# A change to a kernel

A Trainium2 kernel in raw Bass. Each change is traced through the code before it is run; then its result is given, and at the end why.

## The inputs

The reference program's inputs, by name, type and shape:

~~~text
x: float32 [4, 512, 512]
itok_BxS_13_99985: int32 [4, 512]
ctx_2048: float32 [4, 512, 512]
L0_attn_Wq: float32 [512, 512]
L0_attn_Wk: float32 [512, 512]
L0_attn_Wv: float32 [512, 512]
L0_attn_Wo: float32 [512, 512]
L0_ffn_w_gate: float32 [512, 2048]
L0_ffn_w_up: float32 [512, 2048]
L0_ffn_w_down: float32 [2048, 512]
~~~

## The kernel

This version passes the check below. Parts that the changes do not touch are left out, as marked.

~~~python
from contextlib import ExitStack
import concourse.bass as bass
from concourse import mybir
F32 = mybir.dt.float32
F32R = mybir.dt.float32r
BF16 = mybir.dt.bfloat16
F16 = mybir.dt.float16
I32 = mybir.dt.int32
ALU = mybir.AluOpType
ACT = mybir.ActivationFunctionType
AX = mybir.AxisListType
P = 128
# ... lines 13 to 15 left out
def wait_apart(eng, passed, waits):
    for sem, value in waits:
        eng.wait_ge(sem, value)
    eng.sem_inc(passed, 1)
def matmul3(pe, out, a, b, steps, first=0, last=None):
    chain = [(k, i, j) for k in range(steps) for i, j in ((0, 0), (0, 1), (1, 0))]
    last = len(chain) if last is None else last
    for n in range(first, last):
# ... lines 24 to 30 stand in the diff
    HD = D // HEADS
    SLOTS = P // HD
    HPT = P // HD
# ... lines 34 to 37 left out
    RP = 4
    scale = 1.0 / float(T) ** 0.5
    wh, wl = w_split
    with ExitStack() as ctx:
        def sb(name, shape, dt):
            return ctx.enter_context(nc.sbuf_tensor(name, shape, dt))
        def sem(name):
            return ctx.enter_context(nc.semaphore(name))
        x_turned = x_raw[:, :].rearrange("p (k t) -> p k t", k=KT)
        x_res = x_raw[:, :].rearrange("p (r d) -> p r d", r=NB)
        x_hl = [sb("x_hi", [P, KT, T], F32R), sb("x_lo", [P, KT, T], F32R)]
# ... lines 49 to 73 left out
        x1 = [sb(f"x1_{i}", [P, D], F32) for i in range(2)]
# ... lines 75 to 77 left out
        ln = LayerNorm(nc, ctx, "ln1", D)
        bank = [ctx.enter_context(nc.psum_tensor(f"bank{i}", [P, 512], F32)) for i in range(8)]
        S, TP, OB, PJ = bank[0:3], bank[3:5], bank[5:7], bank[7]
        VB, SF, OT, WB = bank[0:4], (bank[3], bank[5], bank[6]), bank[5:7], (bank[4], bank[7])
        SR, TR, OR = len(S), len(TP), len(OB)
# ... lines 83 to 85 left out
        s_xh = sem("s_xh")
        s_xl = sem("s_xl")
# ... lines 88 to 112 left out
        s_ot = sem("s_ot")
        s_oth = sem("s_oth")
        s_otl = sem("s_otl")
# ... lines 116 to 122 stand in the diff
                  8: (38, 2), 9: (45, 2), 10: (52, 2), 11: (59, 3)}
        pieces = {}
        for g, (first, n) in starts.items():
            for i in range(0, 3 * KT, n):
                pieces[first + i // n] = (g, i, i + n)
        split_at = {first + 3 * KT // n: g for g, (first, n) in starts.items()}
# ... lines 129 to 134 left out
        def norm_heads(eng, side, b, m):
            per_batch = (NM - 1, 1)[side]
            n = (b * per_batch + (m if side == 0 else 0)) * 5
            hs = slice(m * HPT, (m + 1) * HPT)
            count = [0]
            def link(ins):
                count[0] += 1
                ins.then_inc(s_t[side], 1)
                eng.wait_ge(s_t[side], n + count[0])
            eng.wait_ge(s_e, b * UPB + (m + 1) * UPM)
            eng.wait_ge(s_c, b * NM + m + 1)
            eng.wait_ge(s_oe, b * NM + m + 1)
# ... lines 147 to 158 left out
            ins = eng.tensor_tensor(o_raw[:, :, hs, :], o_raw[:, :, hs, :],
# ... lines 160 to 162 left out
        PRIMED = 1
        block = ctx.enter_context(nc.Block())
        @block.gpsimd
        def _(pool):
            pool.sem_inc(s_scattered, PRIMED)
            pool.memset(zero[:, :], 0.0).then_inc(s_const, 1)
            pool.memset(mask[:, :], 1.0).then_inc(s_const, 1)
            ln.start(pool)
            route.start(pool)
            pool.memset(ones_bf[:, :], 1.0).then_inc(s_const, 1)
            pool.memset(minus_one[:, :], -1.0).then_inc(s_const, 1)
            for r in range(NB):
                pool.memset(n_up[:, r, :], float((NB - 1 - r) * P)).then_inc(s_const, 1)
            pool.wait_ge(s_const, 4 + NB)
            pool.affine_select(out=mask[:, T - P:T], in_=mask[:, T - P:T], compare_op=ALU.is_ge, fill=0.0,
                               base=0, pattern=[[-1, P]], channel_multiplier=1).then_inc(s_const, 1)
            pool.wait_ge(s_zero, 16)
            pool.wait_ge(route.s_idx_all, 1)
            with pool.Fori(0, B) as b:
                pool.tensor_copy(idx[:, :], idx_all[:, bass.ds(b * NB, NB)]).then_inc(s_idx, 1)
                for m in range(NM - 1):
                    norm_heads(pool, 0, b, m)
                for n in range(NB + 1):
                    if n < NB:
                        ln.rstd(pool, b * NB + n, n)
                    if n > 0:
                        r = n - 1
                        wait_apart(pool, ln.s_passed[1],
                                   [(s_x1, PRIMED + b * NB + r + 1)] + [(s_idx, b + 1)] * (r == 0))
                        pool.indirect_dma_start(sorted_rows, bass.IndirectOffsetOnAxis(idx[:, r:r + 1], 0),
                                                x1[r % 2][:, :], None).then_inc(s_sc[r % 2], 16)
                wait_apart(pool, s_scattered, [(s_sc[i], (b + 1) * (NB // 2) * 16) for i in range(2)])
        NCONST = 5 + NB
        @block.sync
        def _(sp):
# ... lines 198 to 210 left out
            def batch(b, more):
                if more:
                    wait_apart(sp, s_passed_sp, [(s_xl, (b + 1) * KT)])
                    sp.wait_ge(s_z, PRIMED + b * NB)
                    sp.dma_start(x_turned, x_t[b + 1]).then_inc(s_xraw, 16)
                for g in range(G_AHEAD, 2 * NM):
                    stack_up(b, g)
                sp.wait_ge(s_xl, (b + 1 + more) * KT)
                if not more:
                    sp.wait_ge(s_z, PRIMED + b * NB)
                sp.dma_start(x_res, x_rows[b]).then_inc(s_xres, 16)
                if not more:
                    sp.wait_ge(s_pj, B * 2 * NM)
                    for e in range(len(context.raw)):
                        context.load(sp, e)
# ... lines 226 to 236 stand in the diff
            sp.wait_ge(s_const, NCONST)
            tiles = sorted_rows.rearrange("(t p) d -> p t d", p=P)
            zeros = zero[:, :].unsqueeze(1).broadcast_to([P, sorted_rows.shape[0] // P, D])
            sp.dma_start(tiles, zeros).then_inc(s_zero, 16)
# ... lines 241 to 248 stand in the diff
                m, side = g // 2 % NM, g % 2
                if first == 0:
                    pe.wait_ge(s_xl, (b + 1 + g // (2 * NM)) * KT)
                    pe.wait_ge(s_pjl, b * 2 * NM + g)
                ins = matmul3(pe, PJ[:, :], lambda k, i: (wh, wl)[i][side][:, k, m * P:(m + 1) * P],
                              lambda k, j: x_hl[j][:, k, :], KT, first, last)
                if last == 3 * KT:
                    ins.then_inc(s_pj, 1)
# ... lines 257 to 265 left out
            def transposes(b, u):
                _, _, r = units[u]
# ... lines 268 to 270 left out
                for j in range(r + 1):
                    ins = pe.transpose(TP[u % TR][:, j * P:(j + 1) * P], probs[u % RP][:, j * P:(j + 1) * P],
                                       ident[:, :])
                ins.then_inc(s_T, 1)
            def values(b, u):
# ... lines 276 to 283 left out
                for n, (j, half, part) in enumerate(chain):
                    p = (pt_hi, pt_lo)[half][u % RP][:, j * P:(j + 1) * P]
                    ins = pe.matmul(out, p, v3[:, j, part, c:c + HD], start=(n == 0), stop=(n == len(chain) - 1))
# ... lines 287 to 290 left out
            def v_sums(b):
                pe.wait_ge(s_v2, (b + 1) * NB)
                for n in range(NB - 1):
                    for part in range(3):
                        ins = pe.matmul(SF[n][:, :], ones_bf[:, :], v3[:, NB - 1 - n, part, :],
                                        start=(part == 0), stop=(part == 2))
                    ins.then_inc(s_sf, 1)
            def turn_heads(b, r):
# ... lines 299 to 303 left out
                for k in range(KT):
                    ins = pe.transpose(OT[r % 2][:, k * P:(k + 1) * P],
# ... lines 306 to 348 left out
        def _(act):
            def split_proj(b, g):
# ... lines 351 to 353 left out
                act.activation(qk_hl[side][0][:, :], PJ[:, :], ACT.Copy,
                               scale=(scale if side == 0 else 1.0)).then_inc(s_pjh, 1)
# ... lines 356 to 363 left out
            def hi(b, u):
                _, _, r = units[u]
# ... lines 366 to 431 left out
        def _(dve):
# ... lines 433 to 458 left out
            def lo(b, u):
                _, _, r = units[u]
                dve.wait_ge(s_hi, b * UPB + u + 1)
                dve.tensor_tensor(pt_lo[u % RP][:, 0:cols(r)], TP[u % TR][:, 0:cols(r)],
                                  pt_hi[u % RP][:, 0:cols(r)], ALU.subtract).then_inc(s_lo, 1)
# ... lines 464 to 477 left out
            def v_above(b):
                for n in range(NB - 1):
# ... lines 480 to 483 left out
                    else:
                        dve.wait_ge(s_sfe, b * (NB - 1) + n)
                        dve.tensor_tensor(v_tail[:, r, :], SF[n][:, :], v_tail[:, r + 1, :],
                                          ALU.add).then_inc(s_sfe, 1)
# ... lines 488 to 494 left out
            def add_x(b, r):
                dve.wait_ge(s_wo, b * NB + r + 1)
                dve.wait_ge(s_xres, (b + 1) * 16)
                dve.wait_ge(s_x1, PRIMED + b * NB + max(r - 1, 0))
# ... lines 499 to 505 stand in the diff
                    dve.wait_ge(s_sc[r % 2], (b * (NB // 2) + r // 2) * 16)
                ln.scale(dve, z[r % 2], x1[r % 2], b * NB + r, r, s_x1)
            def batch(b, more):
                for u in range(-AHEAD_MAX, UPB - AHEAD_LO):
                    if u + AHEAD_MAX < UPB:
                        maxima(b, u + AHEAD_MAX)
                    if u + AHEAD_LO >= 0:
                        lo(b, u + AHEAD_LO)
# ... lines 514 to 532 left out
                if not more:
                    dve.wait_ge(s_vp, B * NB)
# ... lines 535 to 548 left out
class LayerNorm:
    def __init__(self, nc, ctx, name, D, ring=4):
        self.D = D
        sb = lambda n, shape: ctx.enter_context(nc.sbuf_tensor(f"{name}_{n}", shape, F32))
        self.stats = sb("stats", [P, ring, 6])
        self.mv = sb("mv", [P, ring, 2])
        self.var = sb("var", [P, ring, 1])
        self.r = sb("r", [P, ring, 1])
        self.half = sb("half", [P, 1])
        self.s_half = ctx.enter_context(nc.semaphore(f"{name}_s_half"))
        self.s_passed = [ctx.enter_context(nc.semaphore(f"{name}_s_passed{i}")) for i in range(2)]
        self.s_st = ctx.enter_context(nc.semaphore(f"{name}_s_stats"))
        self.s_mv = ctx.enter_context(nc.semaphore(f"{name}_s_mv"))
        self.s_ve = ctx.enter_context(nc.semaphore(f"{name}_s_ve"))
        self.s_r = ctx.enter_context(nc.semaphore(f"{name}_s_r"))
    def start(self, pool):
        pool.memset(self.half[:, :], -0.5).then_inc(self.s_half, 1)
    def statistics(self, dve, z, s_z, z_count, n, i):
        dve.wait_ge(s_z, z_count)
        dve.bn_stats(self.stats[:, i, :], z[:, :]).then_inc(self.s_st, 1)
        wait_apart(dve, self.s_passed[0], [(self.s_st, n + 1)])
        dve.bn_aggr(self.mv[:, i, :], self.stats[:, i, :]).then_inc(self.s_mv, 1)
    def scale(self, dve, z, out, n, i, s_out):
        dve.wait_ge(self.s_r, n + 1)
        dve.tensor_scalar(out[:, :], z[:, :], self.mv[:, i, 0:1], self.r[:, i, :], ALU.subtract,
                          ALU.mult).then_inc(s_out, 1)
    def rstd(self, pool, n, i):
        wait_apart(pool, self.s_passed[1], [(self.s_mv, n + 1)])
        pool.tensor_scalar(self.var[:, i, :], self.mv[:, i, 1:2], EPS, None, ALU.add).then_inc(self.s_ve, 1)
        pool.wait_ge(self.s_ve, n + 1)
        pool.tensor_tensor(self.r[:, i, :], self.var[:, i, :], self.half[:, :], ALU.pow).then_inc(self.s_r, 1)
class Route:
    def __init__(self, nc, ctx, tok_src, idx_all, tile_expert, N, E, VOCAB):
        NT = N // P
        NS = NT + E - 1
        self.NT, self.NS, self.E, self.per_expert = NT, NS, E, VOCAB // E
        self.tok_src, self.idx_all, self.tile_expert = tok_src, idx_all, tile_expert
        def sb(name, shape, dt=F32):
            return ctx.enter_context(nc.sbuf_tensor(name, shape, dt))
# ... lines 588 to 592 left out
        self.before = sb("before", [P, P], BF16)
# ... lines 594 to 612 left out
    def load(self, sp):
        sp.dma_start(self.tok[:, :], self.tok_src).then_inc(self.s_tok, 16)
    def start(self, pool):
        pool.memset(self.before[:, :], 1.0).then_inc(self.s_c, 1)
        pool.iota(self.tile_i[:, :], [[P, self.NS]], base=0, channel_multiplier=0).then_inc(self.s_c, 1)
        pool.wait_ge(self.s_c, 2)
        pool.affine_select(out=self.before[:, :], in_=self.before[:, :], compare_op=ALU.is_gt, fill=0.0, base=0,
                           pattern=[[1, P]], channel_multiplier=-1).then_inc(self.s_c, 1)
# ... lines 621 to 625 left out
        pe.matmul(tiles, ones, flat, start=True, stop=True).then_inc(self.s_m, 1)
    def chain(self, dve, inside, tiles):
        E, NT = self.E, self.NT
        ge, onehot, run, total, at, at2, base = self.ge, self.onehot, self.run, self.total, self.at, self.at2, self.base
        inside = inside.rearrange("p (e t) -> p e t", e=E)
        tiles = tiles.rearrange("p (e t) -> p e t", e=E)
        count = [0]
        def step(ins):
            count[0] += 1
            ins.then_inc(self.s_v, 1)
            dve.wait_ge(self.s_v, count[0])
# ... lines 637 to 678 left out
def prepare(nc, w_dram, w_split, ident, x_src, x_turned, s_xraw, D):
    KT = D // P
    wh, wl = w_split
    n_w = len(w_dram)
    with ExitStack() as ctx:
        raw = [ctx.enter_context(nc.sbuf_tensor(f"w_raw{i}", [P, KT, D], F32)) for i in range(n_w)]
# ... lines 685 to 687 left out
        block = ctx.enter_context(nc.Block())
        @block.sync
        def _(sp):
            for i in range(n_w):
                sp.dma_start(raw[i][:, :, :], w_dram[i]).then_inc(s_w[i], 16)
            sp.dma_start(x_turned, x_src).then_inc(s_xraw, 16)
        @block.gpsimd
        def _(pool):
            pool.memset(ident[:, :], 0.0).then_inc(s_id, 1)
            pool.wait_ge(s_id, 1)
            pool.affine_select(out=ident[:, :], in_=ident[:, :], compare_op=ALU.not_equal, fill=1.0, base=0,
                               pattern=[[-1, P]], channel_multiplier=1).then_inc(s_id, 1)
        @block.scalar
        def _(act):
            for i in range(n_w):
                act.wait_ge(s_w[i], 16)
                act.activation(wh[i], raw[i][:, :, :], ACT.Copy).then_inc(s_wh, 1)
        @block.vector
        def _(dve):
            for i in range(n_w):
                dve.wait_ge(s_wh, i + 1)
                dve.tensor_tensor(wl[i], raw[i][:, :, :], wh[i].bitcast(F32), ALU.subtract)
class ContextHalves:
    def __init__(self, nc, ctx, src, raw, hi, lo):
        self.src, self.raw, self.hi, self.lo = src, raw, hi, lo
        self.s_in = [ctx.enter_context(nc.semaphore(f"s_ctx{e}")) for e in range(len(raw))]
        self.s_hi = ctx.enter_context(nc.semaphore("s_mh"))
        self.s_lo = ctx.enter_context(nc.semaphore("s_ml"))
    def load(self, sp, e):
        sp.dma_start(self.raw[e], self.src[e]).then_inc(self.s_in[e], 16)
    def cut_hi(self, act, e):
        act.wait_ge(self.s_in[e], 16)
        act.activation(self.hi[:, e], self.raw[e], ACT.Copy).then_inc(self.s_hi, 1)
# ... lines 721 to 730 stand in the diff
    with ExitStack() as ctx:
        def sb(name, shape, dt=F32):
# ... lines 733 to 799 stand in the diff
                if not isinstance(n, int) or n > 1:
                    pe.wait_ge(s_gl, n - 1)
                for k in range(KT):
                    ins = pe.transpose(GB[i][:, k * P:(k + 1) * P], gu[i][:, k * P:(k + 1) * P], ident[:, :])
                ins.then_inc(s_gT, 1)
            def expert_of(n):
                return pe.value_load(tile_expert[0:1, bass.ds(n, 1)], min_val=0, max_val=E - 1)
# ... lines 807 to 813 stand in the diff
                if not isinstance(n, int) or n > 1:
# ... lines 815 to 827 stand in the diff
            tiles(pe, step)
            last(expert_of(NS - 1), NS - 1, 0)
        @block.scalar
        def _(act):
            def x_hi(n, i):
                act.wait_ge(s_xT, n + 1)
                if not isinstance(n, int) or n > 1:
# ... lines 835 to 850 stand in the diff
                act.activation(gt[0][i][:, :, :].rearrange("p k t -> p (k t)"), GB[i][:, :],
                               ACT.Copy).then_inc(s_gh, 1)
# ... lines 853 to 865 stand in the diff
        def _(dve):
            def lo(dst_hl, banks, i, s_in, s_out, n):
                dve.wait_ge(s_in, n + 1)
# ... lines 869 to 889 stand in the diff
    RING = 4
    def __init__(self, nc, ctx, D, J):
        KT = D // P
        self.raw = [ctx.enter_context(nc.sbuf_tensor(f"fw_raw{i}", [P, D], F32)) for i in range(self.RING)]
        self.gate_up = [[ctx.enter_context(nc.sbuf_tensor(f"{n}_{h}", [P, J, KT, P], F32R)) for h in ("hi", "lo")]
                        for n in ("wg", "wu")]
        self.s_raw = [ctx.enter_context(nc.semaphore(f"s_fraw{i}")) for i in range(self.RING)]
# ... lines 897 to 900 left out
    def load(self, sp, n, i, src):
        if not isinstance(n, int) or n >= self.RING:
            sp.wait_ge(self.s_lo, n - self.RING + 1)
        sp.dma_start(self.raw[i % self.RING][:, :], src).then_inc(self.s_raw[i % self.RING], 16)
    def cut_hi(self, act, n, i, dst):
        act.wait_ge(self.s_raw[i % self.RING], (n - i % self.RING) * (16 // self.RING) + 16)
        act.activation(dst, self.raw[i % self.RING][:, :], ACT.Copy).then_inc(self.s_hi, 1)
# ... lines 908 to 914 stand in the diff
    RW = TW // P
    CH = J * P
    NCH = I // CH
    NR = N // TW
# ... lines 919 to 921 left out
    xt = [b[:, 0:KT * N].rearrange("p (k n) -> p k n", k=KT) for b in big]
    with ExitStack() as ctx:
        def sb(name, shape, dt=F32):
            return ctx.enter_context(nc.sbuf_tensor(name, shape, dt))
        def sem(name):
            return ctx.enter_context(nc.semaphore(name))
        wg, wu = weights.gate_up
        wd = [sb(f"wd_{h}", [P, J, D], F32R) for h in ("hi", "lo")]
        sg = [sb(f"fsg{i}", [P, TW]) for i in range(2)]
        h = [sb(f"h{i}", [P, J, TW]) for i in range(2)]
        mag = sb("mag", [P, J, TW])
# ... lines 933 to 941 stand in the diff
        s_g, s_u, s_sg, s_h = sem("s_fg"), sem("s_fu"), sem("s_fsg"), sem("s_fh")
        s_mag, s_ch, s_hh, s_hl = sem("s_mag"), sem("s_ch"), sem("s_hh"), sem("s_hl")
        s_y, s_acc = sem("s_fy"), sem("s_facc")
        s_x3, s_out = sem("s_x3"), sem("s_fout")
# ... lines 946 to 952 stand in the diff
            body(0, True, False)
# ... lines 954 to 965 stand in the diff
        @block.sync
        def _(sp):
            def body(c, first, last):
                for j in range(J):
                    weights.load(sp, PIECES * c + GUP + j, j, down[c][:, j, :])
                if not last:
                    for i in range(GUP):
                        weights.load(sp, PIECES * (c + 1) + i, i, (gate, up)[i % 2][c + 1, i // 2])
            chunks(sp, body)
            for t in range(N // P):
                sp.wait_ge(s_x3, t + 1)
                sp.dma_start(out_rows[t], x2[:, t, :]).then_inc(s_out, 16)
            sp.wait_ge(s_out, N // P * 16)
# ... lines 979 to 1002 stand in the diff
                    ins = pe.transpose(YB[t % RW][:, k * P:(k + 1) * P], x2[:, t, k * P:(k + 1) * P], ident[:, :])
                ins.then_inc(s_xT, 1)
            def inner(c, v):
                r, j = v // J, v % J
                if isinstance(c, int) and c == 0 and j == 0:
                    pe.wait_ge(s_xTl, (r + 1) * RW)
                n = c * NR * J + v
                for m, (w, banks, s_read, s_done) in enumerate(((wg, GB, s_sg, s_g), (wu, UB, s_h, s_u))):
                    if r == 0:
                        pe.wait_ge(s_pl, PIECES * c + 2 * j + m + 1)
                    if not isinstance(n, int) or n >= 2:
                        pe.wait_ge(s_read, n - 1)
                    matmul3(pe, banks[v % 2][:, :], lambda k, i: w[i][:, j, k, :],
                            lambda k, i: xt[i][:, k, r * TW:(r + 1) * TW], KT).then_inc(s_done, 1)
            def outer(c, r, half=None):
# ... lines 1018 to 1023 stand in the diff
                    matmul3(pe, YB[t][:, :], lambda k, i: hs[i][:, k, t * P:(t + 1) * P],
                            lambda k, i: wd[i][:, k, :], J).then_inc(s_y, 1)
            def body(c, first, last):
                for v in range(NR * J):
                    inner(c, v)
                    if first:
                        if v in turned_at:
                            turn(turned_at[v])
                            turn(turned_at[v] + 1)
                    if v % J == J - 1 and (v > J or not first):
# ... lines 1034 to 1040 left out
        def _(act):
# ... lines 1042 to 1044 left out
            def turned_hi(t):
                act.wait_ge(s_xT, t + 1)
                act.activation(xt[0][:, :, t * P:(t + 1) * P],
                               YB[t % RW][:, :].rearrange("p (k t) -> p k t", k=KT), ACT.Copy).then_inc(s_xTh, 1)
# ... lines 1049 to 1054 left out
            def magnitudes(c, r, half=None):
# ... lines 1056 to 1060 left out
                act.activation(mag[:, :, tw], h[r % 2][:, :, tw], ACT.Abs).then_inc(s_mag, 1)
            def kept_hi(c, r, half=None):
# ... lines 1063 to 1065 left out
                act.wait_ge(s_y, RW * n)
                act.activation(hs[0][:, :, tw], h[r % 2][:, :, tw], ACT.Copy).then_inc(s_hh, 1)
            def body(c, first, last):
                for v in range(NR * J):
                    silu(c, v)
                    if first:
                        if v in turned_at:
                            turned_hi(turned_at[v])
                            turned_hi(turned_at[v] + 1)
                    if v % J == 0 and (v > 0 or not first):
                        kept_hi(*before(c, v, 1))
# ... lines 1077 to 1086 stand in the diff
                    if v > (NR - 1) * J and not last:
                        j = v - (NR - 1) * J - 1
                        for i in (2 * j, 2 * j + 1):
# ... lines 1090 to 1093 left out
            for t in range(RW):
                turned_hi(t)
            chunks(act, body)
            for half in range(2):
                kept_hi(NCH - 1, NR - 1, half)
        @block.vector
# ... lines 1100 to 1116 stand in the diff
                    at = slice(i * P, (i + 1) * P)
                    dve.tensor_tensor(xt[1][:, :, at], YB[i % RW][:, :].rearrange("p (k t) -> p k t", k=KT),
                                      xt[0][:, :, at].bitcast(F32), ALU.subtract).then_inc(s_xTl, 1)
            def product(c, v):
# ... lines 1121 to 1125 left out
                if j == 0 and (not isinstance(rr, int) or rr >= 2):
# ... lines 1127 to 1130 left out
            def compare(c, r, half=None):
                n, tw = c * NR + r + (half or 0), tokens(half)
                dve.wait_ge(s_mag, n + 1)
                for i, at in ((0, 0), (1, 3), (2, 5)):
                    w = J - 1 - i
                    dve.tensor_tensor(beats[:, at:at + w, tw],
                                      mag[:, i:i + 1, tw].broadcast_to([P, w, tw.stop - tw.start]),
                                      mag[:, i + 1:J, tw], ALU.is_ge).then_inc(s_ch, 1)
                dve.wait_ge(s_ch, LINKS * n + 3)
            def choose(c, r, half=None):
# ... lines 1141 to 1153 left out
                for j, (op, least) in enumerate(((ALU.is_ge, 1.5), (ALU.is_ge, 0.5), (ALU.is_le, 0.5),
                                                 (ALU.is_le, 1.5))):
                    ins = dve.scalar_tensor_tensor(out=hr[:, j, tw], in0=wins[:, j, tw], scalar=least,
                                                   in1=hr[:, j, tw], op0=op, op1=ALU.mult)
                    if j > 0:
                        ins.then_inc(s_ch, 1)
            def kept_lo(c, r, half=None):
                n, tw = c * NR + r, tokens(half)
                dve.wait_ge(s_hh, n + 1 + (half or 0))
                dve.wait_ge(s_y, RW * n)
                dve.tensor_tensor(hs[1][:, :, tw], h[r % 2][:, :, tw], hs[0][:, :, tw].bitcast(F32),
                                  ALU.subtract).then_inc(s_hl, 1)
            def add_up(c, r, norm):
                n = c * NR + r
                for t in range(RW):
                    dve.wait_ge(s_y, RW * n + t + 1)
                    rows = x2[:, r * RW + t, :]
                    dve.tensor_tensor(rows, YB[t][:, :], rows, ALU.add).then_inc(s_acc, 1)
                    if norm:
                        statistics(c, r, t)
            def statistics(c, r, t):
                ln.statistics(dve, x2[:, r * RW + t, :], s_acc, RW * (c * NR + r) + t + 1, r * RW + t, t)
            def norm_rows(r):
                for t in range(RW):
                    rows = x2[:, r * RW + t, :]
                    ln.scale(dve, rows, rows, r * RW + t, t, s_x3)
            def body(c, first, last):
                for v in range(NR * J):
                    product(c, v)
# ... lines 1183 to 1190 stand in the diff
                        add_up(*before(c, v, 2), last and v >= 2 * J)
                    if v % J == 2 and v >= 2 * J and last:
                        norm_rows(v // J - 2)
# ... lines 1194 to 1200 stand in the diff
                        j = v - (NR - 1) * J - 1
                        for i in (2 * j, 2 * j + 1):
                            gate_up_piece(c, i)
# ... lines 1204 to 1211 stand in the diff
            last = (NCH - 1, NR - 1)
            compare(*last, 0)
            choose(*last, 0)
# ... lines 1215 to 1219 left out
            for t in range(RW):
# ... lines 1221 to 1224 left out
def build(nc, x, x_t, tok, ctx_t, wq, wk, wv, wo, gate, up, down, out):
    B, T, D = x.shape
    N = B * T
    E = ctx_t.shape[0]
    I = down.shape[0]
    VOCAB = 25000
    KT = D // P
    NB = T // P
    NS = N // P + E - 1
# ... lines 1234 to 1240 stand in the diff
        def sb(name, shape, dt):
            return ctx.enter_context(nc.sbuf_tensor(name, shape, dt))
        def sem(name):
            return ctx.enter_context(nc.semaphore(name))
        ident = sb("ident", [P, P], F32)
        idx_all = sb("idx_all", [P, N // P], I32)
        tile_expert = sb("tile_expert", [P, NS], I32)
        s_xraw = sem("s_xraw")
        big = [sb(f"big_{h}", [P, max(E * KT * D, KT * N)], F32R) for h in ("hi", "lo")]
        with nc.sbuf_tensor("w_qk", [P, 4, KT, D], F32R) as w_qk_tile:
            w_qk = w_qk_tile[:, :, :, :]
        rows_kept = sb("rows_kept", [P, N // P, D], F32)
        hi_lo = [b[:, 0:E * KT * D].rearrange("p (e k n) -> p e k n", e=E, k=KT) for b in (big[1], big[0])]
# ... lines 1254 to 1261 stand in the diff
            w_vo = big[0][:, 0:4 * KT * D].rearrange("p (i k n) -> p i k n", i=4, k=KT)
            w_split = [[w_qk[:, i], w_qk[:, 2 + i], w_vo[:, i], w_vo[:, 2 + i]] for i in range(2)]
            x_t = x_t.rearrange("b (k p) t -> b p k t", p=P)
# ... lines 1265 to 1277 stand in the diff
    import numpy as np
    from concourse import bacc
    from concourse.bass_utils import run_bass_kernel_spmd
# ... lines 1281 to 1305 left out
~~~

## The check

Each version is built for the chip and then run in the instruction-level simulator with its race detector on. The run must end, and the outputs must be finite and agree with the reference within bounds. A version can fail by a data race, a semaphore race, a deadlock, NaN or inf, wrong values, a read of memory that it has not written, or a refusal by the build. The simulator fills memory that was never written with NaN and refuses most reads of bytes that still belong to an earlier tile.

## Change 1, to the kernel above

~~~diff
--- before.py
+++ after.py
@@ -24,7 +24,7 @@
         k, i, j = chain[n]
         ins = pe.matmul(out, a(k, i), b(k, j), start=(n == 0), stop=(n == len(chain) - 1))
     return ins
-def attention(nc, w_split, stacks, ident, idx_all, x_t, x_raw, s_xraw, x_rows, x1_rows,
+def attention(nc, w_split, stacks, ident, idx_all, x_t, x_raw, s_xraw, x_rows,
               sorted_rows, route, context, scratch, B, T, D):
     KT = D // P
     NB = T // P
@@ -116,7 +116,6 @@
         s_wo = sem("s_wo")
         s_z = sem("s_z")
         s_x1 = sem("s_x1")
-        s_x1d = [sem(f"s_x1d{i}") for i in range(2)]
         row_blocks = (2, 3, 1, 0)
         units = [(u // UPM, (u // NB) % HPT, row_blocks[u % NB]) for u in range(UPB)]
         starts = {4: (2, 2), 5: (9, 2), 6: (17, 2), 7: (24, 2),
@@ -226,11 +225,6 @@
                 if more:
                     for g in range(2 * NM, 2 * NM + G_AHEAD):
                         stack_up(b, g)
-                for r in range(NB):
-                    sp.wait_ge(s_x1, PRIMED + b * NB + r + 1)
-                    sp.dma_start(x1_rows[b][:, r, :], x1[r % 2][:, :]).then_inc(s_x1d[r % 2], 16)
-            for i in range(2):
-                sp.sem_inc(s_x1d[i], PRIMED)
             route.load(sp)
             for g in range(G_AHEAD):
                 stack_up(0, g)
@@ -241,8 +235,6 @@
             with sp.Fori(0, B - 1) as b:
                 batch(b, True)
             batch(B - 1, False)
-            for i in range(2):
-                sp.wait_ge(s_x1d[i], PRIMED + B * NB // 2 * 16)
         @block.tensor
         def _(pe):
             def project(b, g, first, last):
@@ -499,7 +491,6 @@
                 dve.tensor_tensor(z[r % 2][:, :], WB[r % 2][:, :], x_res[:, r, :], ALU.add).then_inc(s_z, 1)
                 ln.statistics(dve, z[r % 2], s_z, PRIMED + b * NB + r + 1, b * NB + r, r)
             def norm_rows(b, r):
-                dve.wait_ge(s_x1d[r % 2], PRIMED + (b * (NB // 2) + r // 2) * 16)
                 if r < 2:
                     dve.wait_ge(s_scattered, PRIMED + b)
                 else:
@@ -721,10 +712,11 @@
     def cut_lo(self, dve, e):
         dve.wait_ge(self.s_hi, e + 1)
         dve.tensor_tensor(self.lo[:, e], self.raw[e], self.hi[:, e].bitcast(F32), ALU.subtract).then_inc(self.s_lo, 1)
-def experts(nc, context, ident, tile_expert, sorted_rows, out_rows, weights, ffn_src, x1_in, N, E, D):
+def experts(nc, context, ident, tile_expert, sorted_rows, out_rows, weights, ffn_src, N, E, D):
     KT = D // P
     NS = N // P + E - 1
     RING = weights.RING
+    RR = 4
     m_hl = [context.hi, context.lo]
     src = sorted_rows.rearrange("(t p) d -> t p d", p=P)
     dst = out_rows.rearrange("(t p) d -> t p d", p=P)
@@ -733,67 +725,74 @@
             return ctx.enter_context(nc.sbuf_tensor(name, shape, dt))
         def sem(name):
             return ctx.enter_context(nc.semaphore(name))
-        rows = [sb(f"rows{i}", [P, D]) for i in range(2)]
+        rows = [sb(f"rows{i}", [P, D]) for i in range(RR)]
         xt = [[sb(f"xt_{h}{i}", [P, KT, P], F32R) for i in range(2)] for h in ("hi", "lo")]
         sg = [sb(f"sg{i}", [P, D]) for i in range(2)]
         gu = [sb(f"gu{i}", [P, D]) for i in range(2)]
         gt = [[sb(f"gt_{h}{i}", [P, KT, P], F32R) for i in range(2)] for h in ("hi", "lo")]
+        z = [sb(f"ez{i}", [P, D]) for i in range(2)]
         y = [sb(f"y{i}", [P, D]) for i in range(2)]
+        ln = LayerNorm(nc, ctx, "ln2", D)
         bank = [ctx.enter_context(nc.psum_tensor(f"e_bank{i}", [P, 512], F32)) for i in range(8)]
         XB, UB, GB, YB = bank[0:2], bank[2:4], bank[4:6], bank[6:8]
         s_ml = context.s_lo
-        s_rows = [sem(f"s_rows{i}") for i in range(2)]
+        s_rows = [sem(f"s_rows{i}") for i in range(RR)]
         s_xT, s_xh, s_xl = sem("s_xT"), sem("s_xTh"), sem("s_xTl")
         s_u, s_sg, s_gu = sem("s_u"), sem("s_sg"), sem("s_gu")
         s_gT, s_gh, s_gl = sem("s_gT"), sem("s_gTh"), sem("s_gTl")
-        s_y = sem("s_y")
-        s_ye = [sem(f"s_ye{i}") for i in range(2)]
+        s_y, s_z, s_ye = sem("s_y"), sem("s_ez"), sem("s_ye")
         s_yd = [sem(f"s_yd{i}") for i in range(2)]
         block = ctx.enter_context(nc.Block())
         def tiles(eng, step):
             for n in range(3):
-                step(n, n % 2, min(n, 1))
-            with eng.Fori(1, (NS - 3) // 2) as i:
-                step(2 * i + 1, 1, 1)
-                step(2 * i + 2, 0, 1)
-            for n in range(NS - 2, NS):
-                step(n, n % 2, 1 if n < NS - 1 else 2)
-        assert NS % 2 == 1
+                step(n, n, min(n, 1))
+            with eng.Fori(0, (NS - 7) // 4) as i:
+                for d in range(3, 7):
+                    step(4 * i + d, d % 4, 1)
+            for n in range(NS - 4, NS):
+                step(n, n % 4, 1 if n < NS - 1 else 2)
+        assert NS % 4 == 3
         @block.sync
         def _(sp):
-            def load(n, i):
-                sp.wait_ge(s_xT, n - 1)
-                sp.dma_start(rows[i][:, :], src[n]).then_inc(s_rows[i], 16)
-            def store(n, i):
-                sp.wait_ge(s_ye[i], n - i + 2)
-                sp.dma_start(dst[n], y[i][:, :]).then_inc(s_yd[i], 16)
-            sp.dma_start(rows[0][:, :], src[0]).then_inc(s_rows[0], 16)
-            sp.dma_start(rows[1][:, :], src[1]).then_inc(s_rows[1], 16)
-            load(2, 0)
-            with sp.Fori(0, (NS - 3) // 2) as i:
-                load(2 * i + 3, 1)
-                load(2 * i + 4, 0)
-                store(2 * i, 0)
-                store(2 * i + 1, 1)
-            for i in range(RING):
-                weights.load(sp, i, i, ffn_src[i])
-            sp.wait_ge(s_ml, E)
-            for x1_src, x1_dst, s_in in x1_in:
-                sp.dma_start(x1_dst, x1_src).then_inc(s_in, 16)
-            store(NS - 3, 0)
-            store(NS - 2, 1)
+            def load(n, q):
+                if not isinstance(n, int) or n >= RR:
+                    sp.wait_ge(s_z, n - RR + 1)
+                sp.dma_start(rows[q][:, :], src[n]).then_inc(s_rows[q], 16)
+            def store(n, q):
+                sp.wait_ge(s_ye, n + 1)
+                sp.dma_start(dst[n], y[q % 2][:, :]).then_inc(s_yd[q % 2], 16)
+            def step(n, q, where):
+                if not isinstance(n, int) or n + 3 < NS:
+                    load(n + 3, (q + 3) % 4)
+                if where > 0:
+                    store(n - 1, (q + 3) % 4)
+                if isinstance(n, int) and n == NS - 4:
+                    for i in range(RING):
+                        weights.load(sp, i, i, ffn_src[i])
+            for n in range(3):
+                load(n, n)
+            tiles(sp, step)
             for i in range(RING, 2 * RING):
                 weights.load(sp, i, i, ffn_src[i])
-            store(NS - 1, 0)
+            store(NS - 1, (NS - 1) % 4)
             sp.wait_ge(s_yd[0], (NS + 1) // 2 * 16)
             sp.wait_ge(s_yd[1], NS // 2 * 16)
+        @block.gpsimd
+        def _(pool):
+            def step(n, q, where):
+                if where > 0:
+                    ln.rstd(pool, n - 1, (q + 3) % 4)
+            ln.start(pool)
+            tiles(pool, step)
+            ln.rstd(pool, NS - 1, (NS - 1) % 4)
         @block.tensor
         def _(pe):
-            def x_transposes(n, i):
-                pe.wait_ge(s_rows[i], (n - i) * 8 + 16)
-                pe.wait_ge(s_xl, n - 1 if not isinstance(n, int) or n > 1 else 0)
+            def x_transposes(n, q):
+                pe.wait_ge(s_rows[q], (n - q) * 4 + 16)
+                if not isinstance(n, int) or n > 1:
+                    pe.wait_ge(s_xl, n - 1)
                 for k in range(KT):
-                    ins = pe.transpose(XB[i][:, k * P:(k + 1) * P], rows[i][:, k * P:(k + 1) * P], ident[:, :])
+                    ins = pe.transpose(XB[q % 2][:, k * P:(k + 1) * P], rows[q][:, k * P:(k + 1) * P], ident[:, :])
                 ins.then_inc(s_xT, 1)
             def gu_transposes(n, i):
                 pe.wait_ge(s_gu, n + 1)
@@ -807,7 +806,8 @@
             def times_expert(e, out, a):
                 return matmul3(pe, out[:, :], lambda k, i: a[i][:, k, :],
                                lambda k, j: m_hl[j][:, bass.ds(e, 1), k, :].rearrange("p a n -> p (a n)"), KT)
-            def step(n, i, where):
+            def step(n, q, where):
+                i = q % 2
                 e = expert_of(n)
                 e_last = expert_of(n - 1) if where > 0 else None
                 pe.wait_ge(s_xl, n + 1)
@@ -815,13 +815,14 @@
                     pe.wait_ge(s_gu, n - 1)
                 times_expert(e, UB[i], [xt[h][i] for h in range(2)]).then_inc(s_u, 1)
                 if where < 2:
-                    x_transposes(n + 1, 1 - i)
+                    x_transposes(n + 1, (q + 1) % 4)
                 if where > 0:
                     last(e_last, n - 1, 1 - i)
                 gu_transposes(n, i)
             def last(e, n, i):
                 pe.wait_ge(s_gl, n + 1)
-                pe.wait_ge(s_ye[i], n - i)
+                if not isinstance(n, int) or n > 1:
+                    pe.wait_ge(s_z, n - 1)
                 times_expert(e, YB[i], [gt[h][i] for h in range(2)]).then_inc(s_y, 1)
             x_transposes(0, 0)
             pe.wait_ge(s_ml, E)
@@ -835,16 +836,14 @@
                     act.wait_ge(s_u, n - 1)
                 act.activation(xt[0][i][:, :, :].rearrange("p k t -> p (k t)"), XB[i][:, :],
                                ACT.Copy).then_inc(s_xh, 1)
-            x_hi(0, 0)
-            def step(n, i, where):
+            def step(n, q, where):
+                i = q % 2
                 act.wait_ge(s_u, n + 1)
                 if not isinstance(n, int) or n > 1:
                     act.wait_ge(s_gu, n - 1)
                 act.activation(sg[i][:, :], UB[i][:, :], ACT.Silu).then_inc(s_sg, 1)
                 if where < 2:
                     x_hi(n + 1, 1 - i)
-                if where > 0:
-                    y_out(n - 1, 1 - i)
                 act.wait_ge(s_gT, n + 1)
                 if not isinstance(n, int) or n > 1:
                     act.wait_ge(s_y, n - 1)
@@ -853,13 +852,8 @@
                 if isinstance(n, int) and n == NS - 2:
                     for p in range(RING):
                         weights.cut_hi(act, p, p, weights.place(p, 0))
-            def y_out(n, i):
-                act.wait_ge(s_y, n + 1)
-                if not isinstance(n, int) or n > 1:
-                    act.wait_ge(s_yd[i], (n - i) * 8)
-                act.activation(y[i][:, :], YB[i][:, :], ACT.Copy).then_inc(s_ye[i], 2)
+            x_hi(0, 0)
             tiles(act, step)
-            y_out(NS - 1, 0)
             for p in range(RING, 2 * RING):
                 weights.cut_hi(act, p, p, weights.place(p, 0))
         @block.vector
@@ -869,21 +863,38 @@
                 dve.tensor_tensor(dst_hl[1][i][:, :, :].rearrange("p k t -> p (k t)"), banks[i][:, :],
                                   dst_hl[0][i][:, :, :].rearrange("p k t -> p (k t)").bitcast(F32),
                                   ALU.subtract).then_inc(s_out, 1)
-            for e in range(E // 2, E):
-                context.cut_lo(dve, e)
-            lo(xt, XB, 0, s_xh, s_xl, 0)
-            def step(n, i, where):
+            def add(n, q):
+                dve.wait_ge(s_y, n + 1)
+                if not isinstance(n, int) or n > 1:
+                    dve.wait_ge(s_ye, n - 1)
+                dve.tensor_tensor(z[q % 2][:, :], YB[q % 2][:, :], rows[q][:, :], ALU.add).then_inc(s_z, 1)
+                ln.statistics(dve, z[q % 2], s_z, n + 1, n, q)
+            def norm(n, q):
+                if not isinstance(n, int) or n > 1:
+                    dve.wait_ge(s_yd[q % 2], (n - q % 2) * 8)
+                ln.scale(dve, z[q % 2], y[q % 2], n, q, s_ye)
+            def step(n, q, where):
+                i = q % 2
                 dve.wait_ge(s_sg, n + 1)
                 if not isinstance(n, int) or n > 1:
                     dve.wait_ge(s_gT, n - 1)
                 dve.tensor_tensor(gu[i][:, :], UB[i][:, :], sg[i][:, :], ALU.mult).then_inc(s_gu, 1)
                 if where < 2:
                     lo(xt, XB, 1 - i, s_xh, s_xl, n + 1)
+                if where > 0:
+                    add(n - 1, (q + 3) % 4)
                 lo(gt, GB, i, s_gh, s_gl, n)
+                if where > 0:
+                    norm(n - 1, (q + 3) % 4)
                 if isinstance(n, int) and n == NS - 2:
                     for p in range(RING):
                         weights.cut_lo(dve, p, p, weights.place(p, 1), weights.place(p, 0))
+            for e in range(E // 2, E):
+                context.cut_lo(dve, e)
+            lo(xt, XB, 0, s_xh, s_xl, 0)
             tiles(dve, step)
+            add(NS - 1, (NS - 1) % 4)
+            norm(NS - 1, (NS - 1) % 4)
             for p in range(RING, 2 * RING):
                 weights.cut_lo(dve, p, p, weights.place(p, 1), weights.place(p, 0))
 class FfnWeights:
@@ -908,7 +919,7 @@
     def cut_lo(self, dve, n, i, dst, hi):
         dve.wait_ge(self.s_hi, n + 1)
         dve.tensor_tensor(dst, self.raw[i % self.RING][:, :], hi.bitcast(F32), ALU.subtract).then_inc(self.s_lo, 1)
-def ffn(nc, big, x2, weights, s_x1, ident, idx_all, expert_rows, gate, up, down, out_rows, N, D, I):
+def ffn(nc, big, x2, weights, ident, idx_all, expert_rows, gate, up, down, out_rows, N, D, I):
     KT = D // P
     J = 4
     TW = 512
@@ -933,9 +944,7 @@
         beats = sb("beats", [P, 6, TW], BF16)
         wins = sb("wins", [P, J, TW], BF16)
         hs = [sb(f"hs_{x}", [P, J, TW], F32R) for x in ("hi", "lo")]
-        gathered = [mag, hs[0], hs[1], wd[0]]
         ln = LayerNorm(nc, ctx, "ln3", D)
-        ln2 = LayerNorm(nc, ctx, "ln2", D)
         bank = [ctx.enter_context(nc.psum_tensor(f"f_bank{i}", [P, 512], F32)) for i in range(8)]
         GB, UB, YB = bank[0:2], bank[2:4], bank[4:8]
         s_pl = weights.s_lo
@@ -946,7 +955,6 @@
         s_gat = [sem(f"s_gat{i}") for i in range(RW + NR - 1)]
         def gathered_at(t):
             return (s_gat[t], 16) if t < RW else (s_gat[RW + t // RW - 1], RW * 16)
-        s_z2, s_x2 = sem("s_z2"), sem("s_x2")
         s_xT, s_xTh, s_xTl = sem("s_x2T"), sem("s_x2Th"), sem("s_x2Tl")
         block = ctx.enter_context(nc.Block())
         def chunks(eng, body):
@@ -954,12 +962,9 @@
             with eng.Fori(1, NCH - 1) as c:
                 body(c, False, False)
             body(NCH - 1, False, True)
-        normed_at = {v: RW + 2 * v for v in range(J + 2)}
-        turned_at = {v + 1: t for v, t in normed_at.items()}
+        turned_at = {v + 1: RW + 2 * v for v in range(J + 2)}
         def tokens(half):
             return slice(0, TW) if half is None else slice(half * TW // 2, (half + 1) * TW // 2)
-        def down_at(first):
-            return J + 2 if first else J - 1
         def before(c, v, k):
             r = v // J - k
             return (c, r) if r >= 0 else (c - 1, r + NR)
@@ -979,24 +984,18 @@
         @block.gpsimd
         def _(pool):
             def gather(t):
-                dst = gathered[t // RW][:, t % RW, :]
-                pool.indirect_dma_start(dst if t < RW else dst.bitcast(F32), None, expert_rows,
+                pool.indirect_dma_start(x2[:, t, :], None, expert_rows,
                                         bass.IndirectOffsetOnAxis(idx_all[:, t:t + 1], 0)
                                         ).then_inc(gathered_at(t)[0], 16)
-            ln2.start(pool)
-            ln.start(pool)
             for t in range(N // P):
                 gather(t)
-                if t >= RW:
-                    ln2.rstd(pool, t - RW, t % 4)
-            for t in range(N // P - RW, N // P):
-                ln2.rstd(pool, t, t % 4)
+            ln.start(pool)
             for t in range(N // P):
                 ln.rstd(pool, t, t % 4)
         @block.tensor
         def _(pe):
             def turn(t):
-                pe.wait_ge(s_x2, t + 1)
+                pe.wait_ge(*gathered_at(t))
                 if t >= RW:
                     pe.wait_ge(s_xTl, t - RW + 1)
                 for k in range(KT):
@@ -1018,6 +1017,8 @@
                 n = c * NR + r
                 pe.wait_ge(s_pl, PIECES * c + PIECES)
                 pe.wait_ge(s_hl, n + 1 + (half or 0))
+                if isinstance(n, int) and n == 0:
+                    pe.wait_ge(s_xTl, N // P)
                 for t in range(RW) if half is None else range(half * RW // 2, (half + 1) * RW // 2):
                     if not isinstance(n, int) or n >= 1:
                         pe.wait_ge(s_acc, RW * (n - 1) + t + 1)
@@ -1077,10 +1078,8 @@
                     if v % J == J - 1:
                         for half in range(2) if last and v == NR * J - 1 else (None,):
                             magnitudes(c, v // J, half)
-                    if v == down_at(first):
-                        if first:
-                            act.wait_ge(s_z2, N // P)
-                        else:
+                    if v == J - 1:
+                        if not first:
                             act.wait_ge(s_y, RW * (c * NR))
                         for j in range(J):
                             weights.cut_hi(act, PIECES * c + GUP + j, j, wd[0][:, j, :])
@@ -1100,17 +1099,6 @@
         def _(dve):
             def gate_up_piece(c, i):
                 weights.cut_lo(dve, PIECES * (c + 1) + i, i, weights.place(i, 1), weights.place(i, 0))
-            def normed(t):
-                r = t // RW
-                for i in (t, t + 1):
-                    dve.wait_ge(s_x1[r], 16)
-                    dve.wait_ge(*gathered_at(i))
-                    g = gathered[r][:, i % RW, :]
-                    dve.tensor_tensor(x2[:, i, :], x2[:, i, :], g if r == 0 else g.bitcast(F32),
-                                      ALU.add).then_inc(s_z2, 1)
-                    ln2.statistics(dve, x2[:, i, :], s_z2, i + 1, i, i % 4)
-                for i in (t, t + 1):
-                    ln2.scale(dve, x2[:, i, :], x2[:, i, :], i, i % 4, s_x2)
             def turned_lo(t):
                 for i in (t, t + 1):
                     dve.wait_ge(s_xTh, i + 1)
@@ -1183,8 +1171,6 @@
                     if first:
                         if v in turned_at:
                             turned_lo(turned_at[v])
-                        if v in normed_at:
-                            normed(normed_at[v])
                     if v % J == 0 and (v > 0 or not first):
                         kept_lo(*before(c, v, 1))
                     if v % J == 1 and (v >= 2 * J or not first):
@@ -1194,7 +1180,7 @@
                     if v % J == J - 1 and not (last and v == NR * J - 1):
                         compare(c, v // J)
                         choose(c, v // J)
-                    if v == down_at(first):
+                    if v == J - 1:
                         for j in range(J):
                             weights.cut_lo(dve, PIECES * c + GUP + j, j, wd[1][:, j, :], wd[0][:, j, :])
                     if v > (NR - 1) * J and not last:
@@ -1204,8 +1190,6 @@
                 if not last:
                     for i in (2 * J - 2, 2 * J - 1):
                         gate_up_piece(c, i)
-            normed(0)
-            normed(2)
             turned_lo(0)
             turned_lo(2)
             chunks(dve, body)
@@ -1234,7 +1218,6 @@
     def scratch(name, shape):
         return nc.dram_tensor(name, shape, F32, kind="Internal").ap()
     qk_dram = [[scratch(f"{n}_{h}_dram", [P, T]) for h in ("hi", "lo")] for n in "qk"]
-    x1_rows = scratch("x1_dram", [B, T, D])
     sorted_rows = scratch("sorted_dram", [NS * P, D])
     expert_rows = scratch("expert_dram", [NS * P, D])
     with ExitStack() as ctx:
@@ -1254,8 +1237,6 @@
         context = ContextHalves(nc, ctx, ctx_t.rearrange("e (k p) n -> e p k n", p=P),
                                 [rows_kept[:, e * KT:(e + 1) * KT, :] for e in range(E)], *hi_lo)
         x2 = rows_kept[:, :, :]
-        s_x1 = [sem(f"s_x1r{b}") for b in range(B)]
-        x1_blocks = x1_rows.rearrange("b (r p) d -> b p r d", p=P)
         with ExitStack() as actx:
             x_raw = actx.enter_context(nc.sbuf_tensor("x_raw", [P, KT * T], F32))
             x_turned = x_raw[:, :].rearrange("p (k t) -> p k t", k=KT)
@@ -1265,13 +1246,12 @@
             prepare(nc, [w.rearrange("(k p) n -> p k n", p=P) for w in (wq, wk, wv, wo)], w_split, ident,
                     x_t[0], x_turned, s_xraw, D)
             attention(nc, w_split, big[1], ident, idx_all, x_t, x_raw, s_xraw,
-                      x.rearrange("b (r p) d -> b p r d", p=P), x1_blocks, sorted_rows,
+                      x.rearrange("b (r p) d -> b p r d", p=P), sorted_rows,
                       Route(nc, actx, tok, idx_all, tile_expert, N, E, VOCAB), context, qk_dram, B, T, D)
         weights = FfnWeights(nc, ctx, D, 4)
         experts(nc, context, ident, tile_expert, sorted_rows, expert_rows, weights,
-                [(gate, up)[i % 2][0, i // 2] for i in range(8)],
-                [(x1_blocks[b], x2[:, b * NB:(b + 1) * NB, :], s_x1[b]) for b in range(B)], N, E, D)
-        ffn(nc, big, x2, weights, s_x1, ident, idx_all, expert_rows, gate, up,
+                [(gate, up)[i % 2][0, i // 2] for i in range(8)], N, E, D)
+        ffn(nc, big, x2, weights, ident, idx_all, expert_rows, gate, up,
             down.rearrange("(c p j) n -> c p j n", p=P, j=4), out.rearrange("b (r p) d -> (b r) p d", p=P), N, D, I)
 def kernel(x, itok_BxS_13_99985, ctx_2048, L0_attn_Wq, L0_attn_Wk, L0_attn_Wv, L0_attn_Wo, L0_ffn_w_gate,
            L0_ffn_w_up, L0_ffn_w_down):
~~~

### Trace

1. Hunks in order.
- `attention`: `x1_rows`, the SP stores of `x1`, `s_x1d` and its DVE wait go.
- `experts`: `rows` becomes a ring of 4. `z[2]` and LayerNorm "ln2" arrive. `tiles` covers four tiles per trip. SP load and store are rewritten, and a gpsimd block is added. The `YB` reader moves from ACT `y_out` to DVE `add`. `s_z` is new, and `s_ye` becomes one semaphore.
- `ffn`: `gathered`, `ln2` and `normed` go. Gathers write `x2` directly. `turn` waits on `gathered_at`. `outer` gains a wait on `s_xTl`, and the `wd` cuts move to `v == J - 1` in the first chunk.
- `build`: the matching arguments go.

2. Sizes. `turned_at` reaches tiles 14 and 15, so N/P = 16, with D = 512, KT = 4 and NR = 4. `rows_kept[:, e*KT:...]` over 16 blocks and the NS assertion fit E = 4, NS = 19. 19 % 4 = 3 holds. `tiles` gives 0,1,2; then `Fori(0, 3)` gives 3..14; then 15..18. The q values are 3,0,1,2 in the loop and 3,0,1,2 in the tail, always n % 4. Each tile is covered once.

3. Attention: which waits leave with the stores? `x1[r % 2]` had two DMA readers. The scatter remains, guarded by `s_sc[r % 2]` for r ≥ 2 and by `s_scattered >= PRIMED + b` for r < 2. The latter rises only after both scatter counts of batch b-1. The store reader no longer exists, so `s_x1d` guards nothing.

4. SP also lost its per-batch stop on `s_x1`. Could it now run early over `x_raw`? For batch b the `x_turned` load waits `s_xl >= (b+1)*KT` and `s_z >= PRIMED + b*NB`, so every `add_x` before b has read `x_res`. The `x_res` load then waits `s_xl >= (b+2)*KT`. `s_xres` cannot receive batch b+1's increment before DVE passes its waits for b, for the same `s_z` reason. The last batch has its own `s_z` wait. The waits of `stack_up` are left out; within one batch it already ran through g with no `s_x1` stop between, and the printed lines show nothing else it leaned on.

5. Expert row ring. Initial loads are 0,1,2; step 0 loads 3 with no wait; step 1 loads 4 into slot 0 with `s_z >= 1`. That is `add(0)` completed, which itself waited `s_y >= 1`, issued by PE after `x_transposes(0)`. TensorE matmuls complete in program order, so both readers are done. Middle: step 7 loads 10 into slot 2, waiting `s_z >= 7`, the add of tile 6. Last: step 15 loads 18 with `s_z >= 15`; step 16 loads none. PE waits `(n - q) * 4 + 16`: tile 4 gives 32, tile 18 (q = 2) gives 80, the fifth load of slot 2. The next increment of a slot follows the previous PE wait, so no partial counts mix.

6. Does DVE `add` read `rows[q]` before the DMA lands? It waits `s_y >= n+1`; PE passed the `s_rows` wait before the transposes and that matmul. Covered transitively.

7. `YB`. `last(n)` waits `s_z >= n-1`, the add of n-2, the only reader of that bank now. `gt` reuse still waits `s_y >= n-1` on ACT, and DVE's low half follows through `s_gh`. The removal of `y_out` takes no other guard: its `s_yd` wait reappears in `norm`.

8. `z`, `y` and the LayerNorm ring. `add(n)` waits `s_ye >= n-1`, so `scale(n-2)` is finished with `z`. `bn_stats` waits `s_z >= n+1`, `bn_aggr` waits `s_st`, and `scale` waits `s_r`, so each same-engine read-after-write on DVE has its semaphore, which the Trainium skill's VectorE page says the DRAIN does not replace. `stats` and `mv` slots return after four tiles, beyond `s_r >= n-3`. Pool overwrites `r[q]` only after `s_mv >= n+1`, which follows `s_ye >= n-1`. `norm(2)` waits `s_yd[0] >= 16`, `norm(3)` waits `s_yd[1] >= 16`, `norm(18)` waits 144, nine earlier even stores. The final counts 160 and 144 match 10 even and 9 odd stores.

9. `half` is written by `ln.start(pool)` and nothing printed waits `s_half`. Can pow read it early? `rstd` waits `s_ve`, raised by a later Pool instruction over the same partitions. The Trainium skill's GPSIMD page says core k serves its own 16 partitions and starts N+1 only after its share of N; completion needs all cores. Hence `s_ve` covers the memset on each core.

10. Deadlock in step n. DVE: product, `lo xt(n+1)`, `add(n-1)`, `lo gt(n)`, `norm(n-1)`. `add(n-1)` needs PE `last(n-1)`, which needs `s_gl >= n` from DVE step n-1 and `s_z >= n-2`. `lo gt(n)` needs ACT after `gu_transposes(n)`, issued after `last`. `norm(n-1)` needs Pool `rstd(n-1)` and store n-3. SP reaches store n-3 after load n+1, which needs `s_z >= n-2`, a previous DVE step. No cycle.

11. Tail. SP issues weight loads 0..3 at step 15; ACT and DVE cut them at step 17. Loads 4..7 follow SP's store(17), which needs `norm(17)` in DVE step 18; `s_lo` is 4 by then. Store(18) needs `add` and `norm(18)`, placed before the second `cut_lo` group. No circular wait.

12. Four steps per PE trip double `value_load` uses in the loop. The kernel imports `bacc`, which allocates registers; each value is short-lived. The Trainium skill does not say a limit, and no printed line shows an overflow.

13. Space: about 176 KiB in `experts` (big 64, rows_kept 32, weights 40, local 40) plus small tiles, well under 208. `ffn` loses `ln2` only. Eight banks remain.

14. Values. `sorted_rows` holds x1, so z = expert output + x1 row by row, and LN commutes with the gather. Padding rows are zero: variance 0 plus EPS keeps pow finite.

15. `ffn` gathers. `x2` was the context raw copy; its last readers are DVE `cut_lo` in the earlier block. t < 4 waits 16, groups wait 64 on `s_gat[4..6]`, meaning all four landed. DVE `add_up(0, 0)` waits `s_y`, after PE turned all 16 tiles (the last at v = 6; first outer at v = 7).

16. `YB` is used by both turns and `outer`. Moving the `wd` cuts to v = 3 makes `s_pl` reach 12 before tiles 12..15 leave `YB`. Is `outer(0, 0)` then loose? `pe.wait_ge(s_xTl, N // P)` demands 16, and each low half waited `s_xTh`. DVE delivers 16 at v = 6 after PE's turns of v = 6, so it is satisfiable.

17. `wd` at v = 3, chunk 0: no prior reader. ACT waits `s_raw >= 48`, the third load on each slot; SP needs `s_lo` 5..8, all given in `experts`. ACT order (turned_hi, magnitudes, cut_hi) and DVE order (turned_lo, compare, choose, cut_lo) agree. `mag` and `hs` no longer hold gathered rows.

18. Every suspicion closes. The riskiest new access is `outer` writing `YB` while the turned tiles are still being read, closed by `pe.wait_ge(s_xTl, N // P)`; the next is the `rows` reload, closed by `s_z >= n - RR + 1`. Residual risk lies in unseen lines. The forecast is a pass.

Verdict before the run: it passes the check (chance of passing: 86 in 100).

### Result

The version passed the check. It also gave the right result on a Trainium2 chip.

## Why change 1 passed

A near version failed with a data race:

~~~text
PsumBankConflict: PSUM bank conflict (core 0): PE WRITE(f_bank4) and the earlier Activation READ(f_bank4) both use PSUM bank 4, partitions 0-31, and nothing orders them: the earlier instruction is Activation instruction #738 and engine PE is only synchronized with Activation instructions through #737.
Prior Instruction I-10824 : ACT Activation wait:S[s_x2T]>=13 out=[dt.float32r@big_hi_set+1536:[[8192, 128], [2048, 4], [1, 128]]] in=[dt.float32@f_bank4_set:[[512, 128], [1, 512]], 0, 1, 0] func=ActivationFunctionType.Copy  update:S[s_x2Th]++1
[cut]
~~~

From that version to this one:

~~~diff
--- before.py
+++ after.py
@@ -1018,4 +1018,6 @@
                 pe.wait_ge(s_pl, PIECES * c + PIECES)
                 pe.wait_ge(s_hl, n + 1 + (half or 0))
+                if isinstance(n, int) and n == 0:
+                    pe.wait_ge(s_xTl, N // P)
                 for t in range(RW) if half is None else range(half * RW // 2, (half + 1) * RW // 2):
                     if not isinstance(n, int) or n >= 1:
~~~

The weak point is `outer(0, 0)`, which writes `YB[0]`, the bank that turned tile 12 has just used. In the kernel before the change, `down_at(first)` gave v = 6. The `wd` cuts therefore followed `turned_hi(14)`, `turned_hi(15)` and `turned_lo(14)` in queue order, and PE's wait on `s_pl` for all pieces covered every turned read. Now the cuts run at v = 3, when DVE has finished only tiles through 9.

PE's other waits stop short as well. `turn(15)` waits for `s_xTl` 12, which covers tiles 0 to 11. `inner(0, 7)` waits for `s_sg` and `s_h` at 6, and `silu` and `product` of v = 5 stand before the turned reads of tile 12. `pe.wait_ge(s_xTl, N // P)` asks for 16, and each low half follows its high half through `s_xTh`, so both readers are finished.

The near version lacks exactly that wait. Its message names the ACT read of `f_bank4` with wait `s_x2T` >= 13, output at `big_hi` + 1536: 12 × 128, so tile 12. PE was synchronized only through #737, and the read is #738. The rule is in the Trainium skill's PSUM page: two engines may not use one bank and quadrant at once, and nothing arbitrates.

The trace in hindsight. The forecast was right. Step 16 decided it: it asked whether `s_pl` still ordered `outer(0, 0)` behind the turned tiles and closed the doubt with the added wait for 16, delivered at v = 6. The near run confirms that this was the live risk. Step 4 rested on left-out waits of `stack_up`, and step 12 on unseen register limits. The accepted build settles the register doubt for this kernel; the pass shows no race from the SP stores' removal in the run made.

To carry over. When work that raises a semaphore moves earlier in its queue, list what its old position also implied to the waiter, here the last PSUM reads of a reused bank, and check that another wait now covers each of them.
